# A change to a kernel

A Trainium2 kernel in raw Bass. Each change is traced through the code before it is run; then its result is given, and at the end why.

## The inputs

From the reference program:

~~~python
kernel_name = 'mk_cond_seq_d4_seqx_r4_7ec04a'
~~~

The reference program's inputs, by name, type and shape:

~~~text
x: float32 [4, 512, 256]
condB_gatescore: float32 [4]
itok_B_0_15: int32 [4]
itok_B_0_7: int32 [4]
itok_B_34_63: int32 [4]
fside_Bx16xSxS_0: float32 [4, 16, 512, 512]
mask_Bx1xSxS_bk0: bool [4, 1, 512, 512]
L0_cond_Wq: float32 [256, 256]
L0_cond_bq: float32 [256]
L0_cond_Wk: float32 [256, 256]
L0_cond_bk: float32 [256]
L0_cond_Wv: float32 [256, 256]
L0_cond_bv: float32 [256]
L0_cond_Wo: float32 [256, 256]
L0_cond_bo: float32 [256]
L0_cond_W1: float32 [256, 1024]
L0_cond_b1: float32 [1024]
L0_cond_W2: float32 [1024, 256]
L0_cond_b2: float32 [256]
L0_cond_gamma1: float32 [256]
L0_cond_beta1: float32 [256]
L0_cond_gamma2: float32 [256]
L0_cond_beta2: float32 [256]
L1_cond_down_W: float32 [64, 256]
L1_cond_down_b: float32 [64]
L1_cond_up_W: float32 [256, 64]
L1_cond_up_b: float32 [256]
L1_cond_expert_W: float32 [16, 64, 64]
L1_cond_expert_b: float32 [16, 64]
L1_cond_domain_emb: float32 [16, 64]
L1_cond_ln_gamma: float32 [256]
L1_cond_ln_beta: float32 [256]
L2_cond_Wi: float32 [8, 256, 1024]
L2_cond_bi: float32 [8, 1024]
L2_cond_Wo: float32 [8, 1024, 256]
L2_cond_bo: float32 [8, 256]
L2_cond_gamma: float32 [8, 256]
L2_cond_beta: float32 [8, 256]
L3_cond_W_ada: float32 [256, 512]
L3_cond_b_ada: float32 [512]
L3_cond_Wq: float32 [256, 256]
L3_cond_bq: float32 [256]
L3_cond_Wk: float32 [256, 256]
L3_cond_bk: float32 [256]
L3_cond_Wv: float32 [256, 256]
L3_cond_bv: float32 [256]
L3_cond_Wo: float32 [256, 256]
L3_cond_bo: float32 [256]
L3_cond_W1: float32 [256, 1024]
L3_cond_b1: float32 [1024]
L3_cond_W2: float32 [1024, 256]
L3_cond_b2: float32 [256]
L3_cond_g2: float32 [256]
L3_cond_beta2: float32 [256]
~~~

## The kernel

This version passes the check below. Parts that the changes do not touch are left out, as marked.

~~~python
from contextlib import ExitStack
import concourse.bass as bass
from concourse import mybir
P = 128
B, S, D, F = 4, 512, 256, 1024
H, DH = 16, 16
NT = S // P
ND = D // P
NF = F // P
A = 64
E16, E8 = 16, 8
GH = 4
NG = H // GH
HH = H // 2
UNITS = H * NT
QUADS = UNITS // GH
PT_RING = 8
ROW_RING = 16
BIAS_RING = 6
NEG = -1e30
PARTS_Q = 5
PARTS_K = 3
STACK = [(0, 2, 0, 0), (2, 3, 1, 0), (5, 3, 2, 0)]
ALU = mybir.AluOpType
ACT = mybir.ActivationFunctionType
AX_X = mybir.AxisListType.X
F32 = mybir.dt.float32
BF16 = mybir.dt.bfloat16
I32 = mybir.dt.int32
U8 = mybir.dt.uint8
TWO_PI = 6.283185307179586
PI_HI = 6.28125
PI_MID = round((TWO_PI - PI_HI) * 2 ** 23) / 2 ** 23
PI_LO = TWO_PI - PI_HI - PI_MID
PI_LIMIT = 3.1415925
ROUND = 12582912.0
RSQRT_MAGIC = 1597463007.0
ATTENTIONS = [(0, 0), (1, 0), (2, 0), (0, 1), (3, 0), (1, 1), (2, 1), (3, 1)]
ATT = {sl: a for a, sl in enumerate(ATTENTIONS)}
ALL_UNITS = UNITS * len(ATTENTIONS)
BIASED = {a: n for n, a in enumerate(a for a, (_, l) in enumerate(ATTENTIONS) if l == 1)}
TURN_LAG = 2
ACT_LAG = 3
VEC_LAG = 3
SUM_AT = 9
VALUES_AT = 7 + 2
SPREAD_AT = 13
SPREAD_COPY_AT = 14
NORM_AT = 15
EVENTS = []
SLOTS = 4
RSQRT_STEPS = 4 + 3 * 3
def at(tick, engine, step, *args):
    EVENTS.append((tick, engine, step, args))
def plan_norm(t, s, k):
    for i in range(2):
        at(t + i, "v", "stats", s, k, i)
    for i in range(RSQRT_STEPS):
        at(t + 2 + i // SLOTS, f"v{i % SLOTS}", "rsqrt", s, k, i)
    for i in range(2):
        if k in (3, 4, 5):
            at(t + 3 + i, "v", "apply", s, k, i)
            at(t + 5 + i, "v", "apply_late", s, k, i)
        else:
            at(t + 5, "v", "apply", s, k, i)
    if k == 1:
        at(t + 6, "p", "res_l0", s)
    if k == 6:
        at(t + 6, "p", "res_l3", s)
def plan_turn(t, s, k):
    at(t, "pe", "turn_tokens", s, k)
    at(t + 1, "v", "feature_half", s, k)
    at(t + 1, "a", "feature_half", s, k)
def plan_qkv(t, s, l):
    for c in range(2):
        for i in (2 * c, 2 * c + 1):
            u = t + 6 * c
            at(u, "pe", "qk", s, l, i)
            at(u + 1, "a", "hi", s, l, i)
            at(u + 2, "v", "rest", s, l, i)
            at(u + 3, "a", "mid", s, l, i)
            at(u + 4, "v", "lo", s, l, i)
    at(t + 1, "pe", "v", s, l, 0)
    at(t + 2, "v", "v", s, l, 0)
    at(t + 3, "pe", "v", s, l, 1)
    at(t + 4, "v", "v", s, l, 1)
def plan_ffn(t, s, f):
    for j, (dt, da) in enumerate(zip((0, 0, 1, 3, 3, 6, 6, 6), (1, 1, 4, 4, 4, 7, 7, 7))):
        at(t + dt, "pe", "hidden", s, f, j)
        at(t + da, "a", "gelu", s, f, j)
    for i in range(NT):
        at(t + 9 + i, "pe", "ff_out", s, f, i)
    at(t + 11, "v", "ff_add", s, f, 0)
    at(t + 13, "v", "ff_add", s, f, 1)
def plan_out(t, s, l):
    for i in range(2):
        at(t + i, "pe", "project", s, l, i)
        at(t + i + 1, "v", "residual", s, l, i)
def qkv0(t, s):
    plan_turn(t, s, 0)
    plan_qkv(t + 3, s, 0)
def block0(t, s):
    plan_turn(t, s, 1)
    plan_ffn(t + 3, s, 0)
    t += 17
    at(t, "pe", "turn_expert", s)
    plan_turn(t, s, 2)
    at(t + 1, "v", "expert", s)
    at(t + 3, "pe", "down", s)
    at(t + 3, "a", "down", s)
    at(t + 5, "pe", "expert", s)
    at(t + 5, "a", "expert", s)
    at(t + 6, "pe", "up", s)
    at(t + 6, "v", "up_add", s, 0)
    at(t + 7, "v", "up_add", s, 1)
def block2(t, s):
    plan_turn(t, s, 3)
    at(t + 1, "p", "res_l2", s)
    plan_ffn(t + 3, s, 1)
def qkv3(t, s):
    plan_turn(t, s, 4)
    plan_qkv(t + 3, s, 1)
def block3(t, s):
    plan_turn(t, s, 5)
    plan_ffn(t + 3, s, 2)
    at(t + 17, "a", "store", s)
def norm(k):
    return lambda t, s: plan_norm(t, s, k)
STACKS_AT = [(-6, 5)] + [(-28, 4)] * 2 + [(-7, 4)] + [(-28, 4)] * 3 + [(-7, 4)]
BESIDE = [
    [(0, norm(0), 1), (6, qkv0, 1), (24, norm(0), 2)],
    [(11, qkv0, 2), (12, norm(1), 0), (23, block0, 0), (48, norm(3), 0), (55, block2, 0), (72, norm(4), 0)],
    [(21, block0, 1), (15, norm(1), 1), (22, norm(5), 0), (46, qkv3, 0), (47, norm(3), 1), (58, block2, 1),
     (54, norm(0), 3), (76, norm(4), 1)],
    [(15, qkv0, 3), (19, norm(1), 2), (27, block0, 2), (28, norm(5), 1), (52, norm(3), 2)],
    [(11, qkv3, 1), (12, norm(6), 0), (23, block2, 2), (40, block3, 0), (41, norm(4), 2), (48, norm(5), 2)],
    [(11, qkv3, 2), (12, norm(1), 3), (23, block0, 3), (48, norm(3), 3)],
    [(11, block2, 3), (12, norm(6), 1), (28, block3, 1), (29, norm(4), 3), (36, norm(5), 3), (45, qkv3, 3)],
    [(11, norm(6), 2), (17, block3, 2)],
    [(11, norm(6), 3), (17, block3, 3)],
]
OUTPUT_AT = [None, 8, 8, 12, 8, 8, 8, 8, 8]
for _a, (_s, _l) in enumerate(ATTENTIONS):
    for _c, _t in enumerate(STACKS_AT[_a]):
        at(UNITS * _a + _t, "a", "stack", _s, _l, _c)
plan_norm(-20, 0, 0)
at(-14, "v", "setup_scale")
qkv0(-14, 0)
at(10, "v", "setup_angles")
at(10, "a", "setup_sin")
at(20, "v", "setup_silu")
at(21, "pe", "setup")
at(22, "v", "setup_weights")
for _a, _stages in enumerate(BESIDE):
    if _a:
        plan_out(UNITS * _a + OUTPUT_AT[_a], *ATTENTIONS[_a - 1])
    for _t, _plan, _s in _stages:
        _plan(UNITS * _a + _t, _s)
LAST = max(e[0] for e in EVENTS)
FIRST = min(e[0] for e in EVENTS)
def dense_steps(engine):
    steps = {}
    for t, e, step, args in EVENTS:
        if e == engine:
            steps.setdefault(t, []).append((step, args))
    return steps
def order(engine, step, key):
    found = sorted(((t, n, key(args)) for n, (t, e, st, args) in enumerate(EVENTS) if e == engine and st == step),
                   key=lambda x: x[:2])
    out = {}
    for _, _, k in found:
        out.setdefault(k, len(out))
    return out
TURN = order("pe", "turn_tokens", lambda a: a)
NTH = {(s, k): sum(1 for x in TURN if x[1] == k and TURN[x] < n) for (s, k), n in TURN.items()}
FFN = order("pe", "hidden", lambda a: a[:2])
QKV = order("pe", "qk", lambda a: a[:2])
OUTP = order("pe", "project", lambda a: a[:2])
QKV_BEFORE = {sf: sum(1 for t, e, st, a in EVENTS if e == "pe" and st == "qk" and a[2] == 0 and t < t0)
              for t0, sf in sorted((t, a[:2]) for t, e, st, a in EVENTS if e == "pe" and st == "hidden" and a[2] == 0)}
D2 = order("pe", "down", lambda a: a[0])
assert QKV == ATT and OUTP == ATT and all(D2[s] == s for s in range(B))
_gelus = {t for t, e, st, a in EVENTS if st == "gelu"}
ON_ACT = [U % 2 == 1 and not {U + ACT_LAG - 1, U + ACT_LAG - 2} & _gelus for U in range(ALL_UNITS)]
COPIES_A = [sum(ON_ACT[:U]) for U in range(ALL_UNITS + 1)]
LOADS_A = 12
LOADS_B = 9 + 2 * 7 + 6 + 3 + 4 + 1
EXPERT_LOADS = 3
ROW_LOADS = 5
BIAS_PAIRS = UNITS // 2 * len(BIASED)
def build(nc, T, out):
    with ExitStack() as ctx:
        def sb(name, shape, dt=F32):
            return ctx.enter_context(nc.sbuf_tensor(name, shape, dt))
        def sem(name):
            return ctx.enter_context(nc.semaphore(name))
        ident = sb("ident", [P, P])
        causal = sb("causal", [P, P], BF16)
        identb = sb("identb", [P, P], BF16)
        wq = [sb(f"wq{l}", [P, ND, D]) for l in range(2)]
        wk = [sb(f"wk{l}", [P, ND, D]) for l in range(2)]
        wv = [sb(f"wv{l}", [P, ND, D]) for l in range(2)]
        wo = [sb(f"wo{l}", [P, NG, D]) for l in range(2)]
        bqk = [sb(f"bqk{l}", [P, 4]) for l in range(2)]
        bv = [sb(f"bv{l}", [P, D]) for l in range(2)]
        bo = [sb(f"bo{l}", [P, D]) for l in range(2)]
        b2 = [sb(f"b2_{l}", [P, D]) for l in range(2)]
        b1 = [sb(f"b1_{l}", [P, NF]) for l in range(3)]
        norm_w = [sb(f"norm_w{l}", [P, 4]) for l in range(3)]
        w1 = sb("w1", [P, ND, F])
        w2 = sb("w2", [P, NF, D])
        down_t = sb("down_t", [P, ND, A])
        up_t = sb("up_t", [A + 1, D])
        down_b = sb("down_b", [A, 1])
        ln1 = sb("ln1", [P, 2, D])
        exp_w = sb("exp_w", [A, A])
        exp_wt = sb("exp_wt", [A, A])
        exp_b = sb("exp_b", [A, 3])
        l2row = sb("l2row", [P, 3, D])
        ada = sb("ada", [P, 2 * D])
        gate = sb("gate", [P, B])
        idx = sb("idx", [1, 2 * B], I32)
        xy = [sb(f"xy{i}", [P, NT, D]) for i in range(B)]
        x1 = sb("x1", [P, NT, D])
        h = sb("h", [P, NT, D])
        hT = sb("hT", [P, ND, S])
        qs = sb("qs", [P, H, S], BF16)
        ks = sb("ks", [P, H, S], BF16)
        va = [sb(f"va{i}", [P, NT, H, 32]) for i in range(2)]
        pT = sb("pT", [P, PT_RING, NT, P])
        gT = sb("gT", [P, NF, S])
        bias = sb("bias", [P, BIAS_RING, 2, S])
        prob = sb("prob", [P, 3, S])
        mrow = sb("mrow", [P, ROW_RING])
        rsum = sb("rsum", [P, ROW_RING])
        rinv = sb("rinv", [P, 2 * GH])
        rwide = sb("rwide", [P, 2, P])
        negmask = sb("negmask", [P, NT, S], BF16)
        maskraw = sb("maskraw", [P, 2, S], U8)
        spread = sb("spread", [P, 2 * P])
        ctxn = sb("ctxn", [P, NG, S])
        parts = [gT[:, 0:3, :].rearrange("p n t -> p (n t)").bitcast(BF16)[:, 3 * S * i:3 * S * (i + 1)]
                 .rearrange("p (n t) -> p n t", t=S) for i in range(2)]
        rest = [gT[:, 6 + i, :] for i in range(2)]
        aT = gT[0:A, 0, :]
        eT = sb("eT", [A + 1, S])
        stats = sb("stats", [P, NT, 6])
        mv = sb("mv", [P, NT, 2])
        rstd = sb("rstd", [P, NT])
        nwt = sb("nwt", [P, 3, NT])
        scratch = bias[:].rearrange("p r h k -> p (r h) k")
        w_ada = scratch[:, 0:2, :]
        b_ada = scratch[0:B, 2, :]
        ada4 = scratch[0:B, 3, :]
        down_raw = scratch[0:A, 4, 0:D]
        up_raw = scratch[:, 4, D:D + ND * A].rearrange("p (c a) -> p c a", a=A)
        sin_t = scratch[:, 5, 0:96].rearrange("p (n b) -> p n b", b=B)
        tok_i = scratch[:, 5, 96:96 + B].bitcast(I32)
        freq = scratch[:, 5, 104:105]
        q_dram = nc.dram_tensor("q_parts", (H, PARTS_Q, DH, S), BF16).ap()
        k_dram = nc.dram_tensor("k_parts", (H, PARTS_K, DH, S), BF16).ap()
        ada_dram = nc.dram_tensor("ada_rows", (B, 2 * D), F32).ap()
        bank = [ctx.enter_context(nc.psum_tensor(f"bank{i}", [P, S], F32)) for i in range(8)]
        score_bank, turn_bank, ctx_bank, dense_bank = bank[0:2], bank[2:4], bank[4], bank[5:8]
        load_a = sem("load_a")
        load_b = sem("load_b")
        consts = sem("consts")
        setup_v = sem("setup_v")
        setup_p = sem("setup_p")
        setup_a = sem("setup_a")
        setup_t = sem("setup_t")
        ada_out = sem("ada_out")
        x_in = [sem(f"x_in{s}") for s in range(B)]
        expert_in = sem("expert_in")
        rows_in = sem("rows_in")
        mask_in = [sem(f"mask_in{i}") for i in range(2)]
        mask_neg = sem("mask_neg")
        w1_in = sem("w1_in")
        w2_in = sem("w2_in")
        bias_in = [sem(f"bias_in{i}") for i in range(BIAS_RING)]
        masked = sem("masked")
        tok = [sem(f"tok{k}") for k in range(6)]
        t_psum = sem("t_psum")
        hT_a = sem("hT_a")
        hT_v = sem("hT_v")
        qk_psum = sem("qk_psum")
        v_psum = sem("v_psum")
        hi_done = sem("hi_done")
        rest_done = sem("rest_done")
        mid_done = sem("mid_done")
        lo_done = sem("lo_done")
        parts_out = [sem(f"parts_out{i}") for i in range(4)]
        stack_in = [sem(f"stack_in{i}") for i in range(2)]
        v_done = sem("v_done")
        s_psum = sem("s_psum")
        max_done = sem("max_done")
        p_done = sem("p_done")
        pt_psum = sem("pt_psum")
        pt_a = sem("pt_a")
        pt_v = sem("pt_v")
        inv_done = sem("inv_done")
        ctx_psum = sem("ctx_psum")
        spread_psum = sem("spread_psum")
        spread_done = sem("spread_done")
        ctx_norm = sem("ctx_norm")
        wo_psum = sem("wo_psum")
        wo_done = sem("wo_done")
        f1_psum = sem("f1_psum")
        g_done = sem("g_done")
        f2_psum = sem("f2_psum")
        ff_done = sem("ff_done")
        res_pool = sem("res_pool")
        ad_psum = sem("ad_psum")
        ad_act = sem("ad_act")
        ad_wt = sem("ad_wt")
        up_done = sem("up_done")
        vec = sem("vec")
        stored = sem("stored")
        ctx.enter_context(nc.allow_non_contiguous_dma(reason="vectors of a few hundred elements, features on the partitions"))
        block = ctx.enter_context(nc.Block())
        def unit(U):
            a, u = divmod(U, UNITS)
            l = ATTENTIONS[a][1]
            g, t, j = u // (NT * GH), u // GH % NT, u % GH
            return a, l, g, t, j, GH * g + j, (t + 1) * P if l == 0 else S
        def bias_pair(U):
            return (BIASED[U // UNITS] * UNITS + U % UNITS) // 2
        def prob_of(U):
            _, l, _, _, j, _, n = unit(U)
            return prob[:, U % 3, 0:n] if l == 0 else bias[:, bias_pair(U) % BIAS_RING, U % 2, :]
        def res_count(s, layer):
            name, n = {0: ("res_l0", 2), 2: ("res_l2", 1), 3: ("res_l3", 1)}[layer]
            total = 0
            for _, _, step, args in sorted((t, i, st, a) for i, (t, e, st, a) in enumerate(EVENTS)
                                           if e == "p" and st.startswith("res")):
                total += 2 if step == "res_l0" else 1
                if step == name and args[0] == s:
                    return total
        def load_bias(eng, n):
            a = [x for x in BIASED if BIASED[x] == n // (UNITS // 2)][0]
            _, _, _, t, _, hd, _ = unit(UNITS * a + n % (UNITS // 2) * 2)
            src = T["fside_Bx16xSxS_0"][ATTENTIONS[a][0], hd:hd + 2, t * P:(t + 1) * P, :]
            eng.dma_start(bias[:, n % BIAS_RING, :, :], src.rearrange("h p k -> p h k")).then_inc(bias_in[n % BIAS_RING], 16)
        @block.sync
        def _(sp):
# ... lines 346 to 359 left out
            def weights(n, w1_src, w2_src):
                if n:
                    sp.wait_ge(f1_psum, NF * n)
                sp.dma_start(w1[:], w1_src.rearrange("(c p) n -> p c n", p=P)).then_inc(w1_in, 16)
                if n:
                    sp.wait_ge(f2_psum, 2 * n)
                sp.dma_start(w2[:], w2_src.rearrange("(c p) n -> p c n", p=P)).then_inc(w2_in, 16)
            def parts_to_dram(s, l):
                a = ATT[s, l]
                for i in range(4):
                    c, is_k = i // 2, i % 2
                    hs = slice(c * HH, (c + 1) * HH)
                    if a:
                        sp.wait_ge(stack_in[c], 96 * a)
                    sp.wait_ge(lo_done, 4 * a + i + 1)
                    dram, n = (k_dram, PARTS_K) if is_k else (q_dram, PARTS_Q)
                    for j in range(n):
                        sp.dma_start(dram[hs, j].rearrange("h d t -> h (d t)"),
                                     parts[i % 2][:, j % 3, :]).then_inc(parts_out[i], 16)
            def expert(s):
                if s:
                    sp.wait_ge(ad_act, 2 * s)
                e16 = sp.value_load(idx[0:1, s:s + 1], min_val=0, max_val=E16 - 1)
                sp.dma_start(exp_w[:], T["L1_cond_expert_W"][bass.ds(e16, 1)].rearrange("a o i -> (a o) i")).then_inc(expert_in, 16)
                sp.dma_start(exp_b[:, 0:1], T["L1_cond_expert_b"][bass.ds(e16, 1)].rearrange("a o -> o a")).then_inc(expert_in, 16)
                sp.dma_start(exp_b[:, 1:2], T["L1_cond_domain_emb"][bass.ds(e16, 1)].rearrange("a o -> o a")).then_inc(expert_in, 16)
            def rows(s):
                if s:
                    sp.wait_ge(hT_a, TURN[s - 1, 4] + 1)
                    sp.wait_ge(hT_v, TURN[s - 1, 4] + 1)
                else:
                    sp.wait_ge(ada_out, 16)
                e8 = sp.value_load(idx[0:1, B + s:B + s + 1], min_val=0, max_val=E8 - 1)
                sp.dma_start(b1[1][:], T["L2_cond_bi"][bass.ds(e8, 1)].rearrange("a (j p) -> p (a j)", p=P)).then_inc(rows_in, 16)
                for j, name in enumerate(["L2_cond_bo", "L2_cond_gamma", "L2_cond_beta"]):
                    sp.dma_start(l2row[:, j, :], T[name][bass.ds(e8, 1)].rearrange("a d -> (a d)").partition_broadcast(P)).then_inc(rows_in, 16)
                sp.dma_start(ada[:], ada_dram[s].partition_broadcast(P)).then_inc(rows_in, 16)
            def layer_0(s):
                weights(FFN[s, 0], T["L0_cond_W1"], T["L0_cond_W2"])
            def layer_2(s):
                e8 = sp.value_load(idx[0:1, B + s:B + s + 1], min_val=0, max_val=E8 - 1)
                weights(FFN[s, 1], T["L2_cond_Wi"][bass.ds(e8, 1)].rearrange("a d f -> (a d) f"),
                        T["L2_cond_Wo"][bass.ds(e8, 1)].rearrange("a d f -> (a d) f"))
            def layer_3(s):
                weights(FFN[s, 2], T["L3_cond_W1"], T["L3_cond_W2"])
# ... lines 405 to 437 left out
        def _(pool):
            n_const = [0]
            def const(ins):
                n_const[0] += 1
                ins.then_inc(consts, 1)
                pool.wait_ge(consts, n_const[0])
# ... lines 444 to 449 left out
            def late(dst, src):
                pool.dma_start(dst, src).then_inc(load_b, 16)
# ... lines 452 to 469 left out
            late(gate[:], T["condB_gatescore"].partition_broadcast(P))
            for l, name in enumerate(["L0", "L3"]):
                wo_rows = T[f"{name}_cond_Wo"].rearrange("(g j r) n -> j r g n", g=NG, j=GH)
                for j in range(GH):
# ... lines 474 to 500 left out
            def res(ins):
                pooled[0] += 1
                ins.then_inc(res_pool, 1)
                pool.wait_ge(res_pool, pooled[0])
            def res_l0(s):
                pool.wait_ge(tok[1], NT * NTH[s, 1] + NT)
                res(pool.tensor_tensor(x1[:], x1[:], xy[s][:], ALU.subtract))
                res(pool.tensor_tensor(x1[:], x1[:], b2[0][:].unsqueeze(1).broadcast_to([P, NT, D]), ALU.add))
            def res_l2(s):
                pool.wait_ge(rows_in, 16 * ROW_LOADS * (s + 1))
                pool.wait_ge(t_psum, TURN[s, 3] + 1)
                res(pool.tensor_tensor(xy[s][:], xy[s][:], l2row[:, 0:1, :].broadcast_to([P, NT, D]), ALU.add))
            def res_l3(s):
                pool.wait_ge(tok[5], NT * NTH[s, 5] + NT)
                res(pool.tensor_tensor(xy[s][:], xy[s][:], b2[1][:].unsqueeze(1).broadcast_to([P, NT, D]), ALU.add))
            def mask_load(m):
                pool.dma_start(maskraw[:, m % 2, :],
                               T["mask_Bx1xSxS_bk0"][m // NT, 0, m % NT * P:(m % NT + 1) * P, :]).then_inc(mask_in[m % 2], 16)
            def mask_term(m):
                pool.wait_ge(mask_in[m % 2], 16 * (m // 2 + 1))
                pool.tensor_scalar(negmask[:, m % NT, :], maskraw[:, m % 2, :], NEG, None, ALU.mult).then_inc(mask_neg, 1)
                pool.wait_ge(mask_neg, m + 1)
                if m + 2 < NT * B:
                    mask_load(m + 2)
            def mask_pair(n, t):
                pool.wait_ge(bias_in[n % BIAS_RING], 16 * (n // BIAS_RING + 1))
                b_n = bias[:, n % BIAS_RING, :, :]
                pool.tensor_tensor(b_n, b_n, negmask[:, t:t + 1, :].broadcast_to([P, 2, S]), ALU.add).then_inc(masked, 1)
                pool.wait_ge(masked, n + 1)
# ... lines 530 to 532 left out
            for U in range(FIRST, LAST + 1):
                V = U + MASK_AHEAD
# ... lines 535 to 542 left out
        def _(act):
            def exponentials(U):
                a, l, g, t, j, hd, n = unit(U)
                act.wait_ge(max_done, U + 1)
                if l == 0:
                    if U >= 3:
                        act.wait_ge(pt_psum, U - 2)
                    act.activation(prob_of(U), score_bank[U % 2][:, 0:n], ACT.Exp, bias=mrow[:, U % ROW_RING:U % ROW_RING + 1],
                                   accum_out=rsum[:, U % ROW_RING:U % ROW_RING + 1]).then_inc(p_done, 1)
                else:
                    act.activation(prob_of(U), prob_of(U), ACT.Exp, scale=-1.0, bias=mrow[:, U % ROW_RING:U % ROW_RING + 1],
                                   accum_out=rsum[:, U % ROW_RING:U % ROW_RING + 1]).then_inc(p_done, 1)
            def copy(U):
                a, l, g, t, j, hd, n = unit(U)
                act.wait_ge(pt_psum, U + 1)
                if U >= PT_RING:
                    act.wait_ge(ctx_psum, (U - PT_RING) // GH + 1)
                act.activation(pT[:, U % PT_RING, 0:n // P, :],
                               turn_bank[U % 2][:, 0:n].rearrange("p (k q) -> p k q", q=P),
                               ACT.Identity).then_inc(pt_a, 1)
            def spread_copy(p):
                act.wait_ge(spread_psum, p + 1)
                if p:
                    act.wait_ge(ctx_norm, p)
                act.activation(spread[:], ctx_bank[:, 2 * P:4 * P], ACT.Identity).then_inc(spread_done, 1)
            def stack(s, l, c):
                a, hs = ATT[s, l], slice(c * HH, (c + 1) * HH)
                act.wait_ge(parts_out[2 * c], 16 * PARTS_Q * (a + 1))
                act.wait_ge(parts_out[2 * c + 1], 16 * PARTS_K * (a + 1))
                if a:
                    act.wait_ge(s_psum, UNITS * (a - 1) + UNITS // 2 * (c + 1))
                for r, k, q0, k0 in STACK:
                    rows = slice(r * DH, (r + k) * DH)
                    act.dma_start(qs[rows, hs, :],
                                  q_dram[hs, q0:q0 + k].rearrange("h p d t -> (p d) h t")).then_inc(stack_in[c], 16)
                    act.dma_start(ks[rows, hs, :],
                                  k_dram[hs, k0:k0 + k].rearrange("h p d t -> (p d) h t")).then_inc(stack_in[c], 16)
            def feature_half(s, k):
                act.wait_ge(t_psum, TURN[s, k] + 1)
                w = {0: 0, 1: 1, 5: 2}.get(k)
                if w is None:
                    act.activation(hT[:, 0, :], dense_bank[0][:], ACT.Identity).then_inc(hT_a, 1)
                else:
                    act.activation(hT[:, 0, :], dense_bank[0][:], ACT.Identity, scale=norm_w[w][:, 0:1],
                                   bias=norm_w[w][:, 2:3]).then_inc(hT_a, 1)
            def hi(s, l, i):
                a = ATT[s, l]
                act.wait_ge(qk_psum, 4 * a + i + 1)
                n = PARTS_K if i % 2 else PARTS_Q
                if i >= 2:
                    act.wait_ge(parts_out[i - 2], 16 * n * (a + 1))
                elif a:
                    act.wait_ge(parts_out[i + 2], 16 * n * a)
                act.activation(parts[i % 2][:, 0, :], dense_bank[QK_BANK[i]][:], ACT.Identity,
                               bias=bqk[l][:, i:i + 1]).then_inc(hi_done, 1)
            def mid(s, l, i):
                act.wait_ge(rest_done, 4 * ATT[s, l] + i + 1)
                act.activation(parts[i % 2][:, 1, :], rest[i % 2], ACT.Identity).then_inc(mid_done, 1)
            def gelu(s, f, j):
                n = FFN[s, f]
                if j == 0:
                    for i in (2, 3):
                        act.wait_ge(parts_out[i], 16 * (PARTS_K if i % 2 else PARTS_Q) * QKV_BEFORE[s, f])
                if f == 1 and j == 0:
                    act.wait_ge(rows_in, 16 * ROW_LOADS * (s + 1))
                act.wait_ge(f1_psum, NF * n + j + 1)
                act.activation(gT[:, j, :], dense_bank[FF_BANK[j]][:], ACT.Gelu_apprx_sigmoid if f == 2 else ACT.Gelu,
                               bias=b1[f][:, j:j + 1]).then_inc(g_done, 1)
            def down(s):
                act.wait_ge(ad_psum, 5 * D2[s] + 2)
                act.activation(aT, dense_bank[0][0:A, :], ACT.Gelu, bias=down_b[:]).then_inc(ad_act, 1)
            def expert(s):
                act.wait_ge(ad_psum, 5 * D2[s] + 3)
                act.wait_ge(ad_wt, 2 * D2[s] + 2)
                act.activation(eT[0:A, :], dense_bank[1][0:A, :], ACT.Identity, bias=exp_b[:, 2:3]).then_inc(ad_act, 1)
            def store(s):
                act.wait_ge(ff_done, 2 * FFN[s, 2] + 2)
                act.dma_start(out[s].rearrange("(t p) d -> p t d", p=P), xy[s][:]).then_inc(stored, 16)
            def setup_sin():
                act.wait_ge(setup_v, SETUP_ANGLES)
                act.activation(sin_t[:, 14:16, :], sin_t[:, 12:14, :], ACT.Sin).then_inc(setup_a, 1)
                act.wait_ge(setup_a, 1)
                act.activation(sin_t[:, 16:18, :], sin_t[:, 14:16, :], ACT.Exp, scale=-1.0).then_inc(setup_a, 1)
# ... lines 626 to 630 left out
            for U in range(FIRST, max(LAST + 1, ALL_UNITS + NORM_AT)):
                V = U - ACT_LAG
# ... lines 633 to 639 left out
                V = U - SPREAD_COPY_AT
# ... lines 641 to 649 left out
        def _(v):
            n_setup = [0]
            def step(ins):
                n_setup[0] += 1
                ins.then_inc(setup_v, 1)
                v.wait_ge(setup_v, n_setup[0])
            count = [0]
            def link(ins):
                count[0] += 1
                ins.then_inc(vec, 1)
                v.wait_ge(vec, count[0])
            r = lambda i: sin_t[:, i, :]
            def setup_scale():
                v.wait_ge(load_a, 16 * LOADS_A)
                step(v.tensor_scalar(wq[0][:], wq[0][:], 0.25, None, ALU.mult))
                step(v.tensor_scalar(bqk[0][:, 0:4:2], bqk[0][:, 0:4:2], 0.25, None, ALU.mult))
                assert n_setup[0] == SETUP_SCALE
# ... lines 667 to 685 left out
            def setup_silu():
                v.wait_ge(setup_a, 2)
                step(v.tensor_scalar(sin_t[:, 18:20, :], sin_t[:, 16:18, :], 1.0, None, ALU.add))
                step(v.reciprocal(sin_t[:, 20:22, :], sin_t[:, 18:20, :]))
                step(v.tensor_tensor(sin_t[:, 22:24, :], sin_t[:, 20:22, :], sin_t[:, 14:16, :], ALU.mult))
                assert n_setup[0] == SETUP_SILU
            def setup_weights():
                v.wait_ge(setup_t, 3)
                step(v.tensor_tensor(ada4, dense_bank[0][0:B, :], b_ada, ALU.add))
                step(v.tensor_scalar(ada4[:, 0:D], ada4[:, 0:D], 1.0, None, ALU.add))
                assert n_setup[0] == SETUP_ADA
                step(v.tensor_copy(down_t[:], dense_bank[1][:, 0:ND * A].rearrange("p (c a) -> p c a", a=A)))
                step(v.tensor_copy(up_t[0:A, :], dense_bank[2][0:A, 0:D]))
                assert n_setup[0] == SETUP_V
            def state(s, k):
                return x1 if k == 1 else xy[s]
            def stats_of(s, k, i):
                if k == 0:
                    v.wait_ge(x_in[s], 16)
                for t in (2 * i, 2 * i + 1):
                    count[0] += 1
                    v.bn_stats(stats[:, t, :], state(s, k)[:, t, :]).then_inc(vec, 1)
# ... lines 708 to 733 left out
            def norm_rows(k):
                return {3: (ln1[:, 0, :], ln1[:, 1, :]), 4: (l2row[:, 1, :], l2row[:, 2, :]),
                        5: (ada[:, 0:D], ada[:, D:2 * D])}[k]
# ... lines 737 to 763 left out
            def feature_half(s, k):
                v.wait_ge(t_psum, TURN[s, k] + 1)
                w = {0: 0, 1: 1, 5: 2}.get(k)
                if w is None:
                    v.tensor_copy(hT[:, 1, :], dense_bank[1][:]).then_inc(hT_v, 1)
                else:
                    v.tensor_scalar(hT[:, 1, :], dense_bank[1][:], norm_w[w][:, 1:2], norm_w[w][:, 3:4],
                                    ALU.mult, ALU.add).then_inc(hT_v, 1)
            def rest_of(s, l, i):
                v.wait_ge(hi_done, 4 * ATT[s, l] + i + 1)
                v.scalar_tensor_tensor(out=rest[i % 2], in0=dense_bank[QK_BANK[i]][:], scalar=bqk[l][:, i:i + 1],
                                       in1=parts[i % 2][:, 0, :], op0=ALU.add, op1=ALU.subtract).then_inc(rest_done, 1)
            def lo(s, l, i):
                v.wait_ge(mid_done, 4 * ATT[s, l] + i + 1)
                v.tensor_tensor(parts[i % 2][:, 2, :], rest[i % 2], parts[i % 2][:, 1, :],
                                ALU.subtract).then_inc(lo_done, 1)
            def values_out(s, l, i):
                a = ATT[s, l]
                if a < 2:
                    v.wait_ge(consts, CONSTS)
                v.wait_ge(v_psum, 2 * a + i + 1)
                for t in (2 * i, 2 * i + 1):
                    v.tensor_tensor(va[a % 2][:, t, :, 0:DH],
                                    dense_bank[V_BANK[i]][:, (t % 2) * D:(t % 2 + 1) * D].rearrange("p (h d) -> p h d", d=DH),
                                    bv[l][:].rearrange("p (h d) -> p h d", d=DH), ALU.add).then_inc(v_done, 1)
            def pairs(psum):
                return psum[:].rearrange("p (t d) -> p t d", d=D)
            def residual(s, l, i):
                v.wait_ge(wo_psum, 2 * ATT[s, l] + i + 1)
                tt = slice(2 * i, 2 * i + 2)
                dst = xy[s] if l else x1
                link(v.tensor_tensor(dst[:, tt, :], pairs(dense_bank[i]), xy[s][:, tt, :], ALU.add))
                v.tensor_tensor(dst[:, tt, :], dst[:, tt, :], bo[l][:].unsqueeze(1).broadcast_to([P, 2, D]),
                                ALU.add).then_inc(wo_done, 1)
                v.wait_ge(wo_done, 2 * ATT[s, l] + i + 1)
# ... lines 799 to 812 left out
            def expert(s):
                v.wait_ge(ad_psum, 5 * D2[s] + 1)
                v.tensor_copy(exp_wt[:], dense_bank[2][0:A, 0:A]).then_inc(ad_wt, 1)
                v.wait_ge(expert_in, 16 * EXPERT_LOADS * (s + 1))
                v.tensor_tensor(exp_b[:, 2:3], exp_b[:, 0:1], exp_b[:, 1:2], ALU.add).then_inc(ad_wt, 1)
            def up_add(s, i):
                v.wait_ge(ad_psum, 5 * D2[s] + 4 + i)
                tt = slice(2 * i, 2 * i + 2)
                v.tensor_tensor(xy[s][:, tt, :], pairs(dense_bank[UP_BANK[i]]), xy[s][:, tt, :], ALU.add).then_inc(up_done, 1)
                v.wait_ge(up_done, 2 * D2[s] + i + 1)
            def maxima(U):
                a, l, g, t, j, hd, n = unit(U)
                m = mrow[:, U % ROW_RING:U % ROW_RING + 1]
                if l == 0:
                    v.wait_ge(s_psum, U + 1)
                    v.tensor_reduce(m, score_bank[U % 2][:, 0:n], AX_X, ALU.max, negate=True).then_inc(max_done, 1)
                else:
                    if j % 2 == 0:
                        v.wait_ge(masked, bias_pair(U) + 1)
                    v.wait_ge(s_psum, U + 1)
                    v.tensor_tensor_reduce(out=prob_of(U), in0=score_bank[U % 2][:], in1=prob_of(U), scale=-1.0,
                                           scalar=3e38, op0=ALU.add, op1=ALU.min, accum_out=m).then_inc(max_done, 1)
            def copy(U):
                a, l, g, t, j, hd, n = unit(U)
                v.wait_ge(pt_psum, U + 1)
                if U >= PT_RING:
                    v.wait_ge(ctx_psum, (U - PT_RING) // GH + 1)
                v.tensor_copy(pT[:, U % PT_RING, 0:n // P, :],
                              turn_bank[U % 2][:, 0:n].rearrange("p (k q) -> p k q", q=P)).then_inc(pt_v, 1)
            def invert(p):
                u = 2 * GH * p % ROW_RING
                v.wait_ge(p_done, 2 * GH * (p + 1))
                link(v.reciprocal(rinv[:], rsum[:, u:u + 2 * GH]))
                if p:
                    v.wait_ge(spread_psum, p)
                v.tensor_copy(rwide[:].rearrange("p w (j r) -> p (w j) r", r=32),
                              rinv[:].unsqueeze(2).broadcast_to([P, 2 * GH, 32])).then_inc(inv_done, 1)
            def normalize(p):
                a, w = p // (QUADS // 2), p % (QUADS // 2) * 2
                g, t = divmod(w, NT)
                if w == 0 and a:
                    v.wait_ge(wo_psum, 2 * a)
                v.wait_ge(spread_done, p + 1)
                v.tensor_tensor(ctxn[:, g, t * P:(t + 2) * P], ctx_bank[:, 0:2 * P], spread[:], ALU.mult).then_inc(ctx_norm, 1)
# ... lines 857 to 862 left out
            def slot(i, U):
                for name, args in small[i].get(U, []):
                    do[name](*args)
            for U in range(FIRST, max(LAST + 1, ALL_UNITS + NORM_AT + 1)):
                slot(0, U)
                V = U - VEC_LAG
# ... lines 869 to 874 left out
                V = U - SUM_AT
                if 0 <= V < ALL_UNITS and V % (2 * GH) == 0:
                    invert(V // (2 * GH))
                V = U - NORM_AT
# ... lines 879 to 886 left out
        def _(pe):
# ... lines 888 to 901 left out
            def turn_tokens(s, k):
                dense_banks_free(issued)
                src = h if k in (0, 1, 5) else xy[s]
                for t in range(NT):
                    pe.wait_ge(tok[k], NT * NTH[s, k] + t + 1)
                    for c in range(ND):
                        mm = pe.transpose(dense_bank[c][:, t * P:(t + 1) * P], src[:, t, c * P:(c + 1) * P], ident[:])
                mm.then_inc(t_psum, 1)
                issued["turn"] += 1
            def hT_ready(s, k):
                pe.wait_ge(hT_a, TURN[s, k] + 1)
                pe.wait_ge(hT_v, TURN[s, k] + 1)
            def qk(s, l, i):
                if i == 0:
                    hT_ready(s, 0 if l == 0 else 4)
# ... lines 917 to 931 left out
            def v_rows(s, l, i):
                if i:
                    pe.wait_ge(rest_done, 4 * ATT[s, l] + 2)
                for t in (2 * i, 2 * i + 1):
                    for c in range(ND):
                        mm = pe.matmul(dense_bank[V_BANK[i]][:, (t % 2) * D:(t % 2 + 1) * D], hT[:, c, t * P:(t + 1) * P],
                                       wv[l][:, c, :], start=c == 0, stop=c == ND - 1)
                mm.then_inc(v_psum, 1)
            def project(s, l, i):
                if i == 0:
                    dense_banks_free(issued)
                    pe.wait_ge(ctx_norm, QUADS // 2 * (ATT[s, l] + 1))
                for t in (2 * i, 2 * i + 1):
                    for g in range(NG):
                        mm = pe.matmul(dense_bank[i][:, (t % 2) * D:(t % 2 + 1) * D], ctxn[:, g, t * P:(t + 1) * P],
                                       wo[l][:, g, :], start=g == 0, stop=g == NG - 1)
                mm.then_inc(wo_psum, 1)
                if i == 1:
                    issued["out"] += 1
            def hidden(s, f, j):
                n = FFN[s, f]
                if j == 0:
                    hT_ready(s, (1, 3, 5)[f])
                    pe.wait_ge(w1_in, 16 * (n + 1))
                if j >= 3:
                    pe.wait_ge(g_done, NF * n + j - 2)
                for c in range(ND):
                    mm = pe.matmul(dense_bank[FF_BANK[j]][:], w1[:, c, j * P:(j + 1) * P], hT[:, c, :],
                                   start=c == 0, stop=c == ND - 1)
                mm.then_inc(f1_psum, 1)
# ... lines 962 to 974 left out
            def turn_expert(s):
                pe.wait_ge(expert_in, 16 * EXPERT_LOADS * (s + 1))
                pe.wait_ge(ff_done, 2 * FFN[s, 0] + 2)
                pe.transpose(dense_bank[2][0:A, 0:A], exp_w[:], ident[0:A, 0:A]).then_inc(ad_psum, 1)
            def down(s):
                hT_ready(s, 2)
                if not D2[s]:
                    pe.wait_ge(setup_v, SETUP_V)
                for c in range(ND):
                    mm = pe.matmul(dense_bank[0][0:A, :], down_t[:, c, :], hT[:, c, :], start=c == 0, stop=c == ND - 1)
                mm.then_inc(ad_psum, 1)
            def expert(s):
                pe.wait_ge(ad_act, 2 * D2[s] + 1)
                pe.wait_ge(ad_wt, 2 * D2[s] + 1)
                pe.matmul(dense_bank[1][0:A, :], exp_wt[:], aT, start=True, stop=True).then_inc(ad_psum, 1)
            def up(s):
                pe.wait_ge(ad_act, 2 * D2[s] + 2)
                for t in range(NT):
                    mm = pe.matmul(dense_bank[UP_BANK[t // 2]][:, (t % 2) * D:(t % 2 + 1) * D], eT[:, t * P:(t + 1) * P],
                                   up_t[:], start=True, stop=True)
                    if t % 2:
                        mm.then_inc(ad_psum, 1)
                issued["up"] += 1
# ... lines 998 to 1010 left out
            def scores(U):
                a, l, g, t, j, hd, n = unit(U)
                if U % (UNITS // 2) == 0:
                    pe.wait_ge(stack_in[hd // HH], 96 * (a + 1))
                if U >= 2:
                    pe.wait_ge(p_done if unit(U - 2)[1] == 0 else max_done, U - 1)
                mm = pe.matmul(score_bank[U % 2][:, 0:n], qs[:, hd, t * P:(t + 1) * P], ks[:, hd, 0:n],
                               start=True, stop=l == 1)
                if l == 0:
                    mm = pe.matmul(score_bank[U % 2][:, n - P:n], identb[:], causal[:], start=False, stop=True)
                mm.then_inc(s_psum, 1)
            def copied(U):
                pe.wait_ge(pt_v, U - COPIES_A[U])
                if COPIES_A[U]:
                    pe.wait_ge(pt_a, COPIES_A[U])
            def turn(U):
                a, l, g, t, j, hd, n = unit(U)
                pe.wait_ge(p_done, U + 1)
                if U >= 2:
                    copied(U - 1)
                for k in range(n // P):
                    mm = pe.transpose(turn_bank[U % 2][:, k * P:(k + 1) * P], prob_of(U)[:, k * P:(k + 1) * P], ident[:])
                mm.then_inc(pt_psum, 1)
            def values(w):
                a, l, g, t, _, _, n = unit(GH * w)
                copied(GH * (w + 1))
                if w % QUADS == 0:
                    pe.wait_ge(v_done, 4 * (a + 1))
                if w % 2 == 0 and w:
                    pe.wait_ge(ctx_norm, w // 2)
                for k in range(n // P):
                    for j in range(GH):
                        mm = pe.matmul(ctx_bank[32 * j:32 * (j + 1), w % 2 * P:(w % 2 + 1) * P], va[a % 2][:, k, GH * g + j, :],
                                       pT[:, (GH * w + j) % PT_RING, k, :], start=k == 0, stop=k == n // P - 1)
                mm.then_inc(ctx_psum, 1)
            def spread_sums(p):
                pe.wait_ge(inv_done, p + 1)
                if p:
                    pe.wait_ge(spread_done, p)
                for w in range(2):
                    mm = pe.transpose(ctx_bank[:, (2 + w) * P:(3 + w) * P], rwide[:, w, :], ident[:])
                mm.then_inc(spread_psum, 1)
            steps = dense_steps("pe")
            do = {"turn_tokens": turn_tokens, "qk": qk, "v": v_rows, "project": project, "hidden": hidden,
                  "ff_out": ff_out, "turn_expert": turn_expert, "down": down, "expert": expert, "up": up, "setup": setup}
            pe.wait_ge(consts, 2)
            for U in range(FIRST, max(LAST + 1, ALL_UNITS + NORM_AT + 1)):
# ... lines 1058 to 1061 left out
                V = U - TURN_LAG
                if 0 <= V < ALL_UNITS:
                    turn(V)
                V = U - VALUES_AT
                if 0 <= V < ALL_UNITS and V % GH == 0:
                    values(V // GH)
                V = U - SPREAD_AT
# ... lines 1069 to 1072 left out
QK_BANK = (2, 0, 1, 2)
V_BANK = (1, 0)
FF_BANK = (2, 0, 1, 2, 0, 1, 2, 0)
FF_OUT_BANK = (1, 2)
UP_BANK = (2, 0)
MASK_AHEAD = 4
CONST_WO = 4
CONSTS = CONST_WO + 7
SETUP_SCALE = 2
SETUP_ANGLES = SETUP_SCALE + 5 + 2 + 2 * 8
SETUP_SILU = SETUP_ANGLES + 3
SETUP_ADA = SETUP_SILU + 2
SETUP_V = SETUP_ADA + 2
_NAMES = ["x", "condB_gatescore", "itok_B_0_15", "itok_B_0_7", "itok_B_34_63", "fside_Bx16xSxS_0", "mask_Bx1xSxS_bk0"]
# ... lines 1087 to 1090 left out
def kernel(**inputs):
# ... lines 1092 to 1100 left out
    T = {n: nc.dram_tensor("in_" + n, a.shape, mybir.dt.from_np(a.dtype), kind="ExternalInput").ap()
         for n, a in arrays.items()}
    out = nc.dram_tensor("out_0", (B, S, D), F32, kind="ExternalOutput").ap()
# ... lines 1104 to 1107 left out
~~~

## The check

Each version is built for the chip and then run in the instruction-level simulator with its race detector on. The run must end, and the outputs must be finite and agree with the reference within bounds. A version can fail by a data race, a semaphore race, a deadlock, NaN or inf, wrong values, a read of memory that it has not written, or a refusal by the build. The simulator fills memory that was never written with NaN and refuses most reads of bytes that still belong to an earlier tile.

## Change 1, to the kernel above

~~~diff
--- before.py
+++ after.py
@@ -43,7 +43,7 @@
 ACT_LAG = 3
 VEC_LAG = 3
 SUM_AT = 9
-VALUES_AT = 7 + 2
+VALUES_AT = 10
 SPREAD_AT = 13
 SPREAD_COPY_AT = 14
 NORM_AT = 15
@@ -136,8 +136,8 @@
     [(11, qkv3, 1), (12, norm(6), 0), (23, block2, 2), (40, block3, 0), (41, norm(4), 2), (48, norm(5), 2)],
     [(11, qkv3, 2), (12, norm(1), 3), (23, block0, 3), (48, norm(3), 3)],
     [(11, block2, 3), (12, norm(6), 1), (28, block3, 1), (29, norm(4), 3), (36, norm(5), 3), (45, qkv3, 3)],
-    [(11, norm(6), 2), (17, block3, 2)],
-    [(11, norm(6), 3), (17, block3, 3)],
+    [(9, norm(6), 2), (15, block3, 2)],
+    [(9, norm(6), 3), (15, block3, 3)],
 ]
 OUTPUT_AT = [None, 8, 8, 12, 8, 8, 8, 8, 8]
 for _a, (_s, _l) in enumerate(ATTENTIONS):
~~~

### Trace

1. The diff, hunk by hunk.
- `VALUES_AT` goes from 9 to 10. It moves `values(w)` on PE from tick 4w+9 to 4w+10. Touched: `ctx_bank` columns 0:256, `pT`, `va`, `ctx_psum`.
- The last two `BESIDE` rows move `norm(6)` from 11 to 9 and `block3` from 17 to 15, for s = 2 and 3. Touched: `stats`, `h`, `hT`, `gT`, dense banks, and through `_gelus` the `ON_ACT` table.

2. Can the `pT` ring deadlock? `copy(U)` waits `ctx_psum >= (U - PT_RING) // GH + 1`. With w=0, `values(0)` is now at PE tick 10, after `turn(8)` in that tick. `turn(8)` waits `copied(7)`, meaning copies 0..6, none of which needs `ctx_psum`. `copy(8)` needs `ctx_psum` 1 and comes at tick 11. In general `turn(4w+8)` needs copies up to 4w+6, and `copy(4w+6)` needs only w, given by `values(w-1)` at 4w+6. `values(w)` itself waits `copied(4w+4)`. No cycle arises.

3. Is `project` still served? UNITS=64 and QUADS=16. `project` for attention a-1 at 64a+8 waits `ctx_norm` 8a. The last `normalize` is at 64a+7 and the last `values` at 64a+6, so both precede it.

4. How does the move sit against the spread steps? `SPREAD_AT` is 13, and `spread_sums(p)` pairs with units 8p..8p+7, so it runs at 8p+13. `values(2p+1)` was at 4(2p+1)+9 = 8p+13, printed ahead of the spread block in the loop. It is now at 8p+14, after `spread_sums(p)`. `spread_psum` p+1 therefore no longer implies that `values(2p+1)` has finished.

5. Who relied on that? ACT at 8p+14 runs `spread_copy(p)`: `act.wait_ge(spread_psum, p + 1)`, then `ctx_norm` p, then a read of `ctx_bank[:, 2 * P:4 * P]`. PE in tick 8p+14 writes `ctx_bank[32 * j:..., P:2P]`, for p=0 `values(1)` at tick 14. Does anything order the two? `values` with odd w skips its `ctx_norm` wait and waits only `copied(8p+8)`. `turn(8p+12)` before it waits `p_done` 8p+13, which is satisfied before ACT reaches the spread copy, not after it. ACT's pT copies up to unit 8p+11 ask at most `ctx_psum` 2p+1, which is `values(2p)`. No order exists in either direction. The columns are disjoint but the bank and all four quadrants are shared; the Trainium skill's PSUM page says two engines on one bank and quadrant at once collide, even at disjoint columns.

6. Does `normalize(p)` read bytes still being written? It waits only `spread_done` p+1, then reads `ctx_bank[:, 0:2 * P]`. For a middle p, the vector queue at tick 8p+15 first handles `copy(8p+12)`, an even unit and so on VectorE (`ON_ACT` needs odd). That copy waits `ctx_psum >= (8p+4)//4+1` = 2p+2, covering `values(2p+1)`. The middle trips close by that accident.

7. The last trip: ALL_UNITS=512, p=63. `values(127)` is at PE tick 518, `spread_sums(63)` at 517, `spread_copy(63)` at 518, `normalize(63)` at 519. `copy(516)` does not exist, because units stop at 511. `copy(511)` asks `ctx_psum` (503)//4+1 = 126, which is `values(125)`. So nothing on VectorE waits for `values(127)`, which writes columns 128:256 that `normalize(63)` reads. That is a same-byte read/write with no ordering.

8. Do the final `BESIDE` moves add anything? `residual` is at +9 and +10, `stats` now at +9 and +10 for the same i. `plan_out` is added before the stages, so residual i precedes stats i in one tick, and `v.wait_ge(wo_done, ...)` closes its write. `apply` at +14 still precedes `turn_tokens` at +15; the body of `apply` is left out. The previous `h` reader, `turn_tokens(1, 5)` at 384+28, is long past. `ON_ACT` and `COPIES_A` are recomputed together, so `copied` stays consistent. `dense_banks_free` is left out, but PE order project, then turn is kept. No fault shows.

9. Weighing: no wait cycle, and the slot counts hold. The first fault met is at p=0: ACT reading the spread half of `ctx_bank` with PE writing `values(1)` in the same bank, unordered. The last pair adds a race on identical bytes. Wrong values could follow only on some timings, while the missing order exists on all. The forecast is a data race reported on `ctx_bank`.

Verdict before the run: it fails with a data race (chance of passing: 4 in 100).

### Result

The version failed with a data race.

~~~text
PsumBankConflict: PSUM bank conflict (core 0): Activation READ(bank4) and the earlier PE WRITE(bank4) both use PSUM bank 4, partitions 0-31, and nothing orders them: the earlier instruction is PE instruction #113 and engine Activation is only synchronized with PE instructions through #104.
Prior Instruction I-8326 :  PE Matmult out=[dt.float32@bank4_set+128:[[512, 32], [1, 128]]] in=[dt.float32@pT_set+2176:[[4096, 128], [1, 128]], dt.float32@va0_set+512:[[2048, 128], [1, 32]]] start_tensor_calc=False stop_tensor_calc=True tile_size=(128, 32) tile_position=(0, 0) 
Current Instruction I-1225 : ACT Activation wait:S[spread_psum]>=1 out=[dt.float32@spread_set:[[256, 128], [1, 256]]] in=[dt.float32@bank4_set+256:[[512, 128], [1, 256]], 0, 1, 0] func=ActivationFunctionType.Identity  update:S[spread_done]++1
~~~

## Trying a fix

Step 5 found this: Activation's READ of bank4 from column 256 is `spread_copy(0)`, and the PE WRITE at bank4+128 is `values(1)`, now PE instruction #113, beyond #104. `SPREAD_AT` must follow `VALUES_AT`, restoring queue order; that also covers step 7's last pair.

~~~diff
--- before.py
+++ after.py
@@ -45,5 +45,5 @@
 SUM_AT = 9
 VALUES_AT = 10
-SPREAD_AT = 13
+SPREAD_AT = 14
 SPREAD_COPY_AT = 14
 NORM_AT = 15
~~~

At tick 8p+14 PE issues `values(2p+1)` and then `spread_sums(p)`, so `spread_psum` p+1 again covers both, and `spread_done` carries that to `normalize(p)`. The new risk is a wait cycle: ACT at 8p+14 now waits for PE in the same tick. The printed PE waits there need only earlier ACT and vector steps; the left-out dispatch order is the remaining doubt. The moved final stages could still hide a second fault, though none is visible. Chance of passing: 88 in 100.

The patched version passed the check.

The pass confirms that ordering `values(2p+1)` ahead of `spread_sums(p)` closes the fault, though the patched version was not run on a chip. It cures it and keeps the change, giving up the tick between the sums and `spread_copy`. "`SPREAD_AT` must follow `VALUES_AT`" is right as keeping the distance, which has to be at least four ticks, but "must" is too strict: a wait for `ctx_psum` 2p+2 in `spread_copy` would order the pair as well. The moves of `norm(6)` and `block3` were not tested alone.

## Why change 1 failed

The deciding rule is in the message and the Trainium skill's PSUM page: two engines must be ordered per bank and 32-partition quadrant, even at disjoint columns.

Before the change, tick 8p+13 held both PE steps, with `values` printed ahead of the spread block. `spread_psum` then followed the matmuls, which complete in program order.

A chip is exposed too: an overlap raises `PSUM_COLLISION` and can give wrong read data. Whether the two overlap in time there is not run.

The trace in hindsight. The decision came in steps 4 and 5, which hold.

Step 3 is false in one number: "`project` for attention a-1 at 64a+8". `OUTPUT_AT[3]` is 12, so a=3 gives 204, not 200; the later tick leaves its conclusion standing.

Step 6's "It waits only `spread_done` p+1" is not true of every trip: where `w == 0 and a`, `normalize` also waits `wo_psum` 2a. That count comes from `project` at 64a+9, or 64a+13 for a=3, before `values(16a+1)` at 64a+14, so it does not cover those matmuls, and p=63 does not take this wait.

Step 4's tick for `spread_sums(p)` rests on the left-out guard after `V = U - SPREAD_AT`, and the message agrees with it. Step 5's claim about when `p_done` is met rests on left-out ACT loop lines, step 6's place for `copy(8p+12)` on left-out VectorE loop lines, and step 8 on `apply`, the slot order and `dense_banks_free`.

Step 7's second race recounts correctly, but no run reported it. The patched version lacks it: `values(127)` and `spread_sums(63)` share tick 518, with `values` first in the PE loop, and `spread_done` carries that order to `normalize(63)`.

To carry over. When a tick constant moves a PE step past another that increments a semaphore, list every wait on that semaphore and check whether its reader relied on the moved PSUM writes being earlier, by bank and quadrant, including columns it does not read. Check the last trip separately, where waits from later units no longer cover the gap.
